# A change to a kernel

A Trainium2 kernel in raw Bass. Each change is traced through the code before it is run; then its result is given, and at the end why.

## The inputs

From the reference program:

~~~python
kernel_name = 'mk_cond_resid_d4_seqx_r4_0da226'
~~~

The reference program's inputs, by name, type and shape:

~~~text
x: float32 [2, 1024, 256]
cond_64: float32 [2, 64]
fside_16xSxS_0: float32 [16, 1024, 1024]
mask_BxS_bf1: bool [2, 1024]
mask_BxS_bk0: bool [2, 1024]
L0_cond_g_norm: float32 [256]
L0_cond_Wq: float32 [256, 1024]
L0_cond_Wkv: float32 [256, 128]
L0_cond_q_scale: float32 [64]
L0_cond_k_scale: float32 [64]
L0_cond_null_attn_bias: float32 [16]
L0_cond_w0: float32 [1, 256]
L0_cond_b0: float32 [256]
L0_cond_g0: float32 [256]
L0_cond_w1: float32 [256, 256]
L0_cond_b1: float32 [256]
L0_cond_g1: float32 [256]
L0_cond_w2: float32 [256, 16]
L0_cond_b2: float32 [16]
L0_cond_Wout: float32 [1024, 256]
L0_cond_g_out: float32 [256]
L1_cond_g_in: float32 [256]
L1_cond_null_attn_bias: float32 [16]
L1_cond_Wq: float32 [256, 1024]
L1_cond_Wkv: float32 [256, 128]
L1_cond_Wo: float32 [1024, 256]
L1_cond_g_out: float32 [256]
L2_cond_wt: float32 [8, 256]
L2_cond_wg: float32 [8, 64]
L2_cond_w_gate: float32 [8, 256, 128]
L2_cond_w_up: float32 [8, 256, 128]
L2_cond_w_down: float32 [8, 128, 256]
L2_cond_sw_gate: float32 [256, 256]
L2_cond_sw_up: float32 [256, 256]
L2_cond_sw_down: float32 [256, 256]
L3_cond_wt: float32 [8, 256]
L3_cond_wg: float32 [8, 64]
L3_cond_w_gate: float32 [8, 256, 128]
L3_cond_w_up: float32 [8, 256, 128]
L3_cond_w_down: float32 [8, 128, 256]
L3_cond_sw_gate: float32 [256, 256]
L3_cond_sw_up: float32 [256, 256]
L3_cond_sw_down: float32 [256, 256]
~~~

## The kernel

This version passes the check below. Parts that the changes do not touch are left out, as marked.

~~~python
import concourse.bass as bass
from concourse import mybir
from contextlib import ExitStack
F32 = mybir.dt.float32
F16 = mybir.dt.float16
I32 = mybir.dt.int32
U8 = mybir.dt.uint8
ALU = mybir.AluOpType
ACT = mybir.ActivationFunctionType
AX = mybir.AxisListType.X
P = 128
B, S, D = 2, 1024, 256
H, DH = 16, 64
INNER = H * DH
TILES = S // P
KC = D // P
HU = 4
# ... lines 18 to 20 left out
UW = HU * DH
E, M = 8, 128
# ... lines 23 to 27 left out
WS = 256.0
# ... lines 29 to 31 left out
TAB = S + P
# ... lines 33 to 43 left out
    def tile(self, n):
        return (n // (UNITS * HU)) % TILES
# ... lines 46 to 55 left out
def model(nc, a, out):
    plan = Plan()
    N = plan.steps
    ctx = ExitStack()
    with ctx:
# ... lines 61 to 76 left out
        v_s = [sb(f"v_s{i}", [P, B * TILES, 2, DH], F16) for i in range(2)]
        q_a = sb("q_a", [P, 2, HU * P], F16)
        q_b = sb("q_b", [P, 2, HU * P], F16)
        q_n = sb("q_n", [P, UW])
        q_sq = sb("q_sq", [P, UW])
        q_ss = sb("q_ss", [P, HU])
        q_r = sb("q_r", [P, HU])
        xt = sb("xt", [P, 2, 2, B, KC, P], F16)
        xn = sb("xn", [P, B, D])
        st6 = sb("st6", [P, B, 6])
        mv = sb("mv", [P, B, 2])
        rstd = sb("rstd", [P, B])
        k_d = sb("k_d", [P, B, 2 * DH])
        k_sq = sb("k_sq", [P, B, DH])
        k_ss = sb("k_ss", [P, B])
        k_r = sb("k_r", [P, B])
# ... lines 93 to 96 left out
        neg_null = sb("neg_null", [P, 2, HU])
# ... lines 98 to 106 left out
        ot_hi = sb("ot_hi", [P, UW], F16)
        ot_lo = sb("ot_lo", [P, UW], F16)
        y_acc = sb("y_acc", [P, B, D])
# ... lines 110 to 114 left out
        ident = sb("ident", [P, P])
        mhalf = sb("mhalf", [P, 16])
        k_scale = sb("k_scale", [P, DH])
# ... lines 118 to 124 left out
        kn_a = sb("kn_a", [P, 2], F16)
        kn_b = sb("kn_b", [P, 2], F16)
# ... lines 127 to 133 left out
        b2_sb = sb("b2_sb", [H, 1])
# ... lines 135 to 139 left out
        rh = moe_w[:, 0:2048].rearrange("p (k n) -> p k n", k=TILES)
        re = moe_w[:, 2048:4096].rearrange("p (k n) -> p k n", k=TILES)
        rht = moe_w[:, 4096:6144].rearrange("p (c k n) -> p c k n", c=KC, k=TILES)
        rvec = moe_w[:, 6144:7424].rearrange("p (v n) -> p v n", v=5)
        tab = biased[0:H, :, :].rearrange("p a n -> p (a n)")[:, 0:TAB]
# ... lines 145 to 173 left out
            at += size
        sc = [pb(f"sc{i}", [P, S]) for i in range(2)]
# ... lines 176 to 185 stand in the diff
                    x_st x_rs xn xt xt_hi xt_lo kv kv_act kv_r kv_d kv_v k_dup kt k_hi k_lo
                    d_null p_null denom r_den o_null o_raw o_n ot ot_hi ot_lo y y_acc
                    y_st y_rs y_n x_new""")
        f = sems("moe", """xt xt_hi xt_lo logit shifted exp comb gu tenth leaky h h_hi h_lo down y out""")
# ... lines 190 to 210 left out
        for i, pre in ((0, "L2_cond_"), (1, "L3_cond_")):
# ... lines 212 to 217 left out
            jobs.append(([(a[pre + "w_down"].rearrange("e m n -> m e n"), 0, (E, D))],
                         [(*ends("down"), 0, 2048)], None, 0))
            jobs.append(([(a[pre + "sw_gate"].rearrange("(k p) m -> p k m", p=P), 0, (KC, SM)),
                          (a[pre + "sw_up"].rearrange("(k p) m -> p k m", p=P), 512, (KC, SM)),
# ... lines 222 to 228 stand in the diff
            for hi, lo, at, size in ends_:
                step = min(PIECE, per) if gain is not None else PIECE
                for c in range(0, size, step):
                    w = min(step, size - c)
                    pieces.append((jn, hi[:, c:c + w], lo[:, c:c + w], at + c, w, gain,
                                   (at + c) // per if gain is not None else 0))
            job_end.append(len(pieces))
        stage_value = []
        so_far = [0, 0]
# ... lines 238 to 243 stand in the diff
            for src, at_, (c, n_) in jobs[jn][0]:
                eng.dma_start(stage[:, jn % 2, at_:at_ + c * n_].rearrange("p (c n) -> p c n", c=c),
                              src).then_inc(s_stage[jn % 2], 16)
# ... lines 247 to 262 left out
        NU = N // HU
        U0 = NU // 2
        STEP_N = UNITS * HU
# ... lines 266 to 268 left out
        def _(sp):
# ... lines 270 to 273 left out
            sp.dma_start(b2_sb[:, :], a["L0_cond_b2"].rearrange("(h a) -> h a", a=1)).then_inc(s_in["w2"], 16)
            load_job(sp, 2)
            sp.wait_ge(setup["tab"], 2)
            sp.wait_ge(setup["pad"], 1)
            for hg in range(HG):
                dst = bass.AP(table.tensor, hg * HU * P * (TAB + P), [[P * (TAB + P), HU], [TAB + P + 1, P], [1, TAB]])
                sp.dma_start(dst, tab[hg * HU:(hg + 1) * HU, :].unsqueeze(1).to_broadcast([HU, P, TAB]))\
                    .then_inc(table_in[hg], 16)
# ... lines 282 to 288 stand in the diff
                load_job(sp, jn)
            for ch in range(CHUNKS):
# ... lines 291 to 296 left out
        def _(pool):
            gp = nc.gpsimd
            chain = [0]
            def link(ins):
                chain[0] += 1
                ins.then_inc(pool_chain, 1)
                pool.wait_ge(pool_chain, chain[0])
            gp.memset(mhalf[:, :], -0.5).then_inc(setup["mhalf"], 1)
            link(gp.memset(ident[:, :], 0.0))
            gp.affine_select(out=ident[:, :], in_=ident[:, :], compare_op=ALU.not_equal, fill=1.0, base=0,
                             pattern=[[-1, P]], channel_multiplier=1).then_inc(setup["ident"], 1)
            link(gp.iota(rel_i[:, :], [[-P, TILES]], base=S - 1, channel_multiplier=-1))
            gp.tensor_copy(rel_f[:, :], rel_i[:, :]).then_inc(setup["rel"], 1)
            gp.memset(tab[:, S:TAB], NEG).then_inc(setup["pad"], 1)
            gp.memset(kn_b[:, :], 0.0).then_inc(setup["kn0"], 1)
            gp.memset(ones64[:, :], 1.0).then_inc(setup["ones"], 1)
# ... lines 313 to 322 left out
            def piece(n):
                jn, hi, lo, at_, w, gain, gc = pieces[n]
# ... lines 325 to 331 left out
                gp.tensor_tensor(lo, src, hi, ALU.subtract).then_inc(job_done, 1)
            split = [0]
# ... lines 334 to 337 left out
            def rel_rstd(r):
                pool.wait_ge(setup["stats"], r + 1)
                link(gp.tensor_scalar(r_rs[:, :], r_mv[:, :, 1], EPS, 0.0, ALU.add, ALU.add))
                gp.tensor_tensor(r_rs[:, :], r_rs[:, :], mhalf[:, 0:TILES], ALU.pow).then_inc(setup["rstd"], 1)
# ... lines 342 to 344 left out
            gp.tensor_scalar(null_r[:, :], null_r[:, :], 1e12, 1.0, ALU.min, ALU.mult).then_inc(setup["nrinv"], 1)
# ... lines 346 to 349 left out
            for n in range(FIRST, LAST):
                m, k = divmod(n, HU)
                for T in range(STEPS):
                    n0 = T * STEP_N
                    if n == n0 - 18:
                        pool.wait_ge(s["x_st"], T + 1)
# ... lines 356 to 362 stand in the diff
                    if n == n0 - 10 and T < TILES:
                        pool.wait_ge(s["kv_d"], T + 1)
                        gp.tensor_copy(k_d[:, :, DH:2 * DH], k_d[:, :, 0:DH]).then_inc(s["k_dup"], 1)
                if k == 1 and 1 <= m <= NU:
# ... lines 367 to 369 left out
                    if u >= 1:
                        pool.wait_ge(s["ot"], u)
# ... lines 372 to 384 stand in the diff
                if at_g == 0 and TILES * HG <= g < STEPS * HG:
                    t = (g // HG) % TILES
# ... lines 387 to 395 left out
                if k == 0 and 1 <= m <= NU:
# ... lines 397 to 400 left out
                    gp.tensor_tensor(denom[:, :], rows[:, u % 2, :], p_null[:, :], ALU.add).then_inc(s["denom"], 1)
# ... lines 402 to 406 left out
                for p_ in range(STEPS * B):
                    T, bt = divmod(p_, B)
                    mu = T * UNITS + (HG - 1) * B + bt
                    if n == HU * (mu + 2):
                        pool.wait_ge(s["y_st"], p_ + 1)
                        link(gp.tensor_scalar(y_rs[:, :], y_mv[:, 1:2], EPS, 0.0, ALU.add, ALU.add))
                        gp.tensor_tensor(y_rs[:, :], y_rs[:, :], mhalf[:, 0:1], ALU.pow).then_inc(s["y_rs"], 1)
                    if n == HU * (mu + 2) + 2:
                        pool.wait_ge(s["y_n"], p_ + 1)
# ... lines 416 to 422 stand in the diff
            for en in range(2 * CHUNKS * EB):
                if split[0] < len(pieces):
                    split_to(split[0] + 1)
# ... lines 426 to 429 left out
        def _(act):
            ac = nc.scalar
            for i, v in enumerate(("w0", "b0", "g0", "b1", "g1")):
                act.dma_start(rvec[:, i, :], bcast(a["L0_cond_" + v], D)).then_inc(s_in["rel"], 16)
            act.dma_start(k_scale[:, :], bcast(a["L0_cond_k_scale"], DH)).then_inc(s_in["head"], 16)
            act.dma_start(q_scale[:, :], bcast(a["L0_cond_q_scale"], DH)).then_inc(s_in["head"], 16)
            for i, pre in ((0, "L0_cond_"), (1, "L1_cond_")):
                act.dma_start(g_in[i][:, :], a[pre + ("g_norm" if i == 0 else "g_in")].rearrange("(k p) -> p k", p=P),
                              allow_slow_non_contiguous=True).then_inc(s_in["head"], 16)
                act.dma_start(g_out[i][:, :], bcast(a[pre + "g_out"], D)).then_inc(s_in["head"], 16)
                act.dma_start(null_b[i][:, :], bcast(a[pre + "null_attn_bias"], H)).then_inc(s_in["head"], 16)
# ... lines 441 to 451 left out
            act.wait_ge(setup["nt"], 1)
            ac.activation(kn_a[:, :], aux[:, 0:2 * P].rearrange("p (l n) -> p l n", l=2)[:, :, 0], ACT.Copy)\
# ... lines 454 to 466 stand in the diff
                    u = plan.unit(i)
                    act.wait_ge(s["biased"], i + 1)
                    if i >= 2:
                        act.wait_ge(s["pt"], plan.groups_done(i - 2))
                    if i % HU == 0 and u >= 2:
                        act.wait_ge(s["denom"], u - 1)
                    ac.activation(probs[:, i % 2, 0:w], biased[:, i % 2, 0:w], ACT.Exp,
                                  bias=neg_max[:, u % 2, i % HU:i % HU + 1], scale=-1.0,
                                  accum_out=rows[:, u % 2, i % HU:i % HU + 1]).then_inc(s["probs"], 1)
                if k == 3 and 0 <= m + 2 < NU:
                    u = m + 2
# ... lines 478 to 484 stand in the diff
                    if u >= 1:
                        act.wait_ge(s["o_null"], u)
                    ac.activation(p_null[:, :], d_null[:, :], ACT.Exp).then_inc(s["p_null"], 1)
                if k == 1 and 0 <= m + 2 < NU:
# ... lines 489 to 497 stand in the diff
                        layer, t = divmod(T, TILES)
                        if n == n0 - 16:
# ... lines 500 to 514 stand in the diff
                                                  scale=1.0 / WS).then_inc(s["kv_act"], 1)
                            ac.activation(v_s[layer][:, t::TILES, 0, :], kv_ps[:, :, DH:2 * DH], ACT.Copy, scale=1.0 / WS)\
                                .then_inc(s["kv_act"], 1)
# ... lines 518 to 529 stand in the diff
                        gi = now[j]
                        nb = plan.groups[gi][2]
                        act.wait_ge(s["pt"], gi + 1)
# ... lines 533 to 538 left out
            def x_hi(cn):
                for kc, bank in enumerate((op, aux)):
                    act.wait_ge(f["xt"], KC * cn + kc + 1)
                    if cn >= 2 and kc == 0:
                        act.wait_ge(f["gu"], EB * (cn - 1))
                    ac.activation(mx_hi[:, cn % 2, kc, :], bank[:, :], ACT.Copy).then_inc(f["xt_hi"], 1)
            def gate_exp(cn):
                act.wait_ge(f["shifted"], cn + 1)
                ac.activation(gl[1][:, :, :], gl[0][:, :, :], ACT.Exp).then_inc(f["exp"], 1)
# ... lines 548 to 564 left out
        def _(dve):
            ve = nc.vector
            chain = [0]
            def link(ins):
                chain[0] += 1
                ins.then_inc(dve_chain, 1)
                dve.wait_ge(dve_chain, chain[0])
# ... lines 572 to 584 left out
            ve.tensor_tensor(kn_b[0:DH, :], aux[0:DH, 0:2 * P].rearrange("p (l n) -> p l n", l=2)[:, :, 0],
                             kn_a[0:DH, :], ALU.subtract).then_inc(setup["nkb"], 1)
            dve.wait_ge(setup["mt"], 1)
# ... lines 588 to 596 left out
            last.then_inc(setup["cb"], 1)
            dve.wait_ge(setup["lg"], 1)
            ve.tensor_scalar(lg_half[:, :, :, :].rearrange("p l b e -> p (l b e)"), op[:, 64:96], 0.5, None, ALU.mult)\
                .then_inc(setup["lgh"], 1)
            dve.wait_ge(s_in["rel"], 5 * 16)
            dve.wait_ge(setup["rel"], 1)
            for k in range(TILES):
                last = ve.scalar_tensor_tensor(rh[:, k, :], rvec[:, 0, :], rel_f[:, k:k + 1], rvec[:, 1, :],
                                               ALU.mult, ALU.add)
            link(last)
            for r in range(2):
# ... lines 608 to 616 stand in the diff
                link(last)
                for k in range(TILES):
                    last = ve.bn_aggr(r_mv[:, k, :], r_st[:, k, :])
                last.then_inc(setup["stats"], 1)
                dve.wait_ge(setup["rstd"], r + 1)
                for k in range(TILES):
                    last = ve.tensor_scalar(rh[:, k, :], rh[:, k, :], r_mv[:, k, 0:1], r_rs[:, k:k + 1],
                                            ALU.subtract, ALU.mult)
# ... lines 625 to 641 stand in the diff
                    u = plan.unit(i)
                    g = i // (2 * HU)
# ... lines 644 to 646 left out
                    if i % HU == 0:
                        dve.wait_ge(s["null"], u + 1)
# ... lines 649 to 659 left out
                if k == 1 and 1 <= m <= NU:
                    u = m - 1
                    dve.wait_ge(s["denom"], u + 1)
                    ve.reciprocal(r_den[:, :], denom[:, :]).then_inc(s["r_den"], 1)
                    dve.wait_ge(s["o_null"], u + 1)
# ... lines 665 to 676 stand in the diff
                    tiles = [bt * TILES + t for bt in range(B)]
                    if n == n0 - 18:
# ... lines 679 to 686 left out
                    if n == n0 - 17:
                        dve.wait_ge(s["x_rs"], T + 1)
                        for bt in range(B):
# ... lines 690 to 711 stand in the diff
                    hg = (u % UNITS) // B
# ... lines 713 to 719 stand in the diff
                    for T in range(STEPS):
                        n0 = T * STEP_N
# ... lines 722 to 740 stand in the diff
                        dve.wait_ge(s["y"], u + 1)
                        if (u % UNITS) // B == 0:
# ... lines 743 to 753 stand in the diff
                    if j < len(now):
                        gi = now[j]
                        nb = plan.groups[gi][2]
                        dve.wait_ge(s["p_hi"], gi + 1)
                        ve.tensor_tensor(p_lo[:, gi % 4, 0:nb * P], tp[gi % 2][:, 0:nb * P],
                                         p_hi[:, gi % 4, 0:nb * P], ALU.subtract).then_inc(s["p_lo"], 1)
                    if j == 0:
                        small()
                if k == 1 and 0 <= m + 2 < U0:
                    u = m + 2
# ... lines 764 to 769 stand in the diff
                    if n == HU * (mu + 2):
                        dve.wait_ge(s["y_acc"], mu + 1)
                        link(ve.bn_stats(y_st[:, :], y_acc[:, bt, :]))
                        ve.bn_aggr(y_mv[:, :], y_st[:, :]).then_inc(s["y_st"], 1)
                    if n == HU * (mu + 2) + 1:
                        dve.wait_ge(s["y_rs"], p_ + 1)
                        ve.tensor_scalar(y_n[:, :], y_acc[:, bt, :], y_mv[:, 0:1], y_rs[:, 0:1],
                                         ALU.subtract, ALU.mult).then_inc(s["y_n"], 1)
            def x_lo(cn):
                for kc, bank in enumerate((op, aux)):
                    dve.wait_ge(f["xt_hi"], KC * cn + kc + 1)
                    ve.tensor_tensor(mx_lo[:, cn % 2, kc, :], bank[:, :], mx_hi[:, cn % 2, kc, :], ALU.subtract)\
                        .then_inc(f["xt_lo"], 1)
            def over_e(t_):
                return t_[:, :].unsqueeze(2).to_broadcast([P, CHUNK, E])
            def gate_shift(cn):
# ... lines 786 to 792 left out
                ve.tensor_tensor(gl[0][:, :, :], gl[2][:, :, :], over_e(gm[0]), ALU.subtract).then_inc(f["shifted"], 1)
# ... lines 794 to 854 left out
        def _(pe):
            te = nc.tensor
            def three(out_, l_hi, l_lo, r_hi, r_lo, first, last):
                te.matmul(out_, l_hi, r_hi, start=first, stop=False)
                te.matmul(out_, l_hi, r_lo, start=False, stop=False)
                return te.matmul(out_, l_lo, r_hi, start=False, stop=last)
# ... lines 861 to 867 left out
            for l in range(2):
                for kc in range(KC):
                    at_ = (l * KC + kc) * E
# ... lines 871 to 874 left out
            for l in range(2):
                for b in range(B):
                    at_ = 64 + (l * B + b) * E
                    last = te.matmul(op[:, at_:at_ + E], cond_b[:, b, :], wg_t[:, l, :], start=True, stop=True)
            last.then_inc(setup["lg"], 1)
            for r in range(2):
                pe.wait_ge(setup["h"], r + 1)
                for kc in range(KC):
                    for k in range(TILES):
                        last = te.transpose(sc[kc][:, k * P:(k + 1) * P], rh[:, k, kc * P:(kc + 1) * P], ident[:, :])
                    last.then_inc(setup["pt"], 1)
                pe.wait_ge(setup["t"], KC * (r + 1))
                if r == 0:
# ... lines 888 to 892 left out
                    last.then_inc(setup["mm"], 1)
                else:
                    pe.wait_ge(s_in["w2"], 2 * 16)
                    for i in range(2):
                        for kc in range(KC):
                            last = te.matmul(tp[i][0:H, :], w2_sb[:, kc, :],
# ... lines 899 to 909 stand in the diff
                bt = plan.unit(n) % B
                nk = plan.tile(n) + 1
                u = plan.unit(n)
                if gi == plan.first_group[n] and h == 0 and u >= 1:
                    pe.wait_ge(s["o_raw"], u)
                if gi == plan.first_group[n] and plan.unit(n) % UNITS == 0 and h == 0:
                    pe.wait_ge(s["kv_v"], plan.unit(n) // UNITS + 1)
                pe.wait_ge(s["p_lo"], gi + 1)
                o_h = op[:, h * DH:(h + 1) * DH]
                for jj in range(nb):
                    j = j0 + jj
                    v_hi = v_s[layer][:, bt * TILES + j, 0, :]
                    v_lo = v_s[layer][:, bt * TILES + j, 1, :]
                    cols = slice(jj * P, (jj + 1) * P)
                    last = three(o_h, p_hi[:, gi % 4, cols], p_lo[:, gi % 4, cols], v_hi, v_lo,
                                 j == 0, j == nk - 1)
# ... lines 926 to 931 stand in the diff
                    bt, h = u % B, i % HU
                    if i == 0:
                        pe.wait_ge(setup["penalty"], 2)
                        pe.wait_ge(setup["mm"], 3)
                    if h == 0:
                        pe.wait_ge(s["q_dup"], u + 1)
                        pe.wait_ge(s["q_lo"], u + 1)
                        if u % UNITS == 0:
                            pe.wait_ge(s["k_lo"], u // UNITS + 1)
                    if i >= 2:
# ... lines 942 to 947 stand in the diff
                        te.matmul(o_, q_a[:, u % 2, cols], k_a[layer][:, bt, c0:c0 + cw], start=True, stop=False)
                        last = te.matmul(o_, q_b[:, u % 2, cols], k_b[layer][:, bt, c0:c0 + cw],
                                         start=False, stop=True)
# ... lines 951 to 987 stand in the diff
                def small():
                    for T in range(STEPS):
# ... lines 990 to 1038 stand in the diff
                now, before = plan.at(n), plan.at(n - 1)
                for j in range(max(1, len(now), len(before))):
                    if j < len(now):
# ... lines 1042 to 1049 left out
                        last.then_inc(s["pt"], 1)
# ... lines 1051 to 1053 left out
                        small()
            def x_t(cn):
# ... lines 1056 to 1063 stand in the diff
                        if kc == 1:
                            pe.wait_ge(f["shifted"], cn)
# ... lines 1066 to 1070 left out
                    last.then_inc(f["xt"], 1)
            def logits(cn):
                layer = cn // CHUNKS
                pe.wait_ge(f["xt_lo"], KC * (cn + 1))
                for i_ in range(CHUNK):
                    cols = slice(i_ * P, (i_ + 1) * P)
# ... lines 1077 to 1098 left out
            def down(en):
# ... lines 1100 to 1107 left out
                for i_ in range(CHUNK):
                    if i_ % 2 == 0 and en >= 1:
                        pe.wait_ge(f["y"], CHUNK * (en - 1) + i_ + 2)
                    cols = slice(i_ * P, (i_ + 1) * P)
# ... lines 1112 to 1134 left out
    for name, value in inputs.items():
# ... lines 1136 to 1143 left out
~~~

## The check

Each version is built for the chip and then run in the instruction-level simulator with its race detector on. The run must end, and the outputs must be finite and agree with the reference within bounds. A version can fail by a data race, a semaphore race, a deadlock, NaN or inf, wrong values, a read of memory that it has not written, or a refusal by the build. The simulator fills memory that was never written with NaN and refuses most reads of bytes that still belong to an earlier tile.

## Change 1, to the kernel above

~~~diff
--- before.py
+++ after.py
@@ -176,10 +176,16 @@
         tp = [pb(f"tp{i}", [P, 512]) for i in range(2)]
         op = pb("op", [P, 512])
         aux = pb("aux", [P, 512])
+        def free_banks(n):
+            return n < N - 4 and all(plan.tile(max(i, 0)) < TILES // 2 for i in range(n + 1, n + 4))
+        def banks(n):
+            if free_banks(n):
+                return aux, sc[n // 2 % 2][:, 512:1024]
+            return aux, aux
         def sems(part, names):
             return {name: sem(part + "_" + name) for name in names.split()}
         setup = sems("setup", """mhalf ident rel kn0 place ones penalty big pad nss nrinv nkd nt nka nkb
-                    mt mtd cb lg lgh stats rstd z exp h pt t mm tab""")
+                    mt mtd cb lg lgh stats rstd z tanh h pt t mm tab""")
         s = sems("attn", """scores bias biased probs
                     pt p_hi p_lo pv
                     q_proj q_sq q_ss q_r q_nd q_na q_t q_hi q_lo q_dup q_null null
@@ -222,7 +228,7 @@
                           (a[pre + "sw_down"].rearrange("(k p) m -> p k m", p=P), 1024, (SM // P, D))],
                          [(*ends("sgate"), 0, 512), (*ends("sup"), 512, 512),
                           (*ends("sdown"), 1024, 512)], None, 0))
-        PIECE = 512
+        PIECE = 256
         pieces = []
         job_end = []
         for jn, (_, ends_, gain, per) in enumerate(jobs):
@@ -238,6 +244,10 @@
         for jn, (loads, *_rest) in enumerate(jobs):
             so_far[jn % 2] += 16 * len(loads)
             stage_value.append(so_far[jn % 2])
+        def kv_acts(T):
+            return 5 * min(T + 1, TILES) + 3 * max(0, T + 1 - TILES)
+        def load_at(jn):
+            return 4 * (jn - 3) + 1
         def load_job(eng, jn):
             if jn >= 2:
                 eng.wait_ge(job_done, job_end[jn - 2])
@@ -282,7 +292,7 @@
             n_jobs = 3
             for g in range(STEPS * HG):
                 load_bias(sp, g)
-                if n_jobs < 10 and g % 2 == 1:
+                if n_jobs < 10 and g == load_at(n_jobs):
                     load_job(sp, n_jobs)
                     n_jobs += 1
             for jn in range(n_jobs, len(jobs)):
@@ -356,7 +366,7 @@
                         link(gp.tensor_scalar(rstd[:, :], mv[:, :, 1], EPS, 0.0, ALU.add, ALU.add))
                         gp.tensor_tensor(rstd[:, :], rstd[:, :], mhalf[:, 0:B], ALU.pow).then_inc(s["x_rs"], 1)
                     if n == n0 - 12 and T < TILES:
-                        pool.wait_ge(s["kv_act"], 3 * (T + 1))
+                        pool.wait_ge(s["kv_act"], kv_acts(T))
                         link(gp.tensor_tensor(k_r[:, :], k_ss[:, :], mhalf[:, 0:B], ALU.pow))
                         gp.tensor_scalar(k_r[:, :], k_r[:, :], 1e12 / WS, 1.0, ALU.min, ALU.mult)\
                             .then_inc(s["kv_r"], 1)
@@ -372,13 +382,11 @@
                     gp.tensor_tensor(o_n[:, :, :], o_raw[:, :, :],
                                      r_den[:, :].unsqueeze(2).to_broadcast([P, HU, DH]), ALU.mult)\
                         .then_inc(s["o_n"], 1)
-                if k == 3 and 0 <= m + 2 < NU:
-                    u = m + 2
-                    pool.wait_ge(s["q_hi"], u + 1)
-                    gp.tensor_copy(q_a[0:DH, u % 2, :], q_b[0:DH, u % 2, :]).then_inc(s["q_dup"], 1)
                 if k == 1 and 0 <= m + 2 < U0:
                     u = m + 2
                     pool.wait_ge(s["q_ss"], u + 1)
+                    if u >= 1:
+                        pool.wait_ge(s["q_nd"], u)
                     link(gp.tensor_tensor(q_r[:, :], q_ss[:, :], mhalf[:, 0:HU], ALU.pow))
                     gp.tensor_scalar(q_r[:, :], q_r[:, :], 1e12 / WS, 1.0, ALU.min, ALU.mult).then_inc(s["q_r"], 1)
                 g, at_g = divmod(n + 8, 2 * HU)
@@ -416,7 +424,7 @@
                         link(gp.tensor_tensor(y_g[:, :], y_n[:, :], g_out[T // TILES][:, :], ALU.mult))
                         x_t = x[:, bt * TILES + T % TILES, :]
                         gp.tensor_tensor(x_t, x_t, y_g[:, :], ALU.add).then_inc(s["x_new"], 1)
-                if k == 1 and split[0] < job_end[9] and n >= 2 * HU * (2 * (pieces[split[0]][0] - 3) + 1):
+                if k == 2 and split[0] < job_end[9] and n >= 2 * HU * load_at(pieces[split[0]][0]):
                     split_to(split[0] + 1)
             split_to(job_end[9])
             pool.wait_ge(s["biased"], N)
@@ -454,13 +462,14 @@
                 .then_inc(setup["nka"], 1)
             for r in range(2):
                 act.wait_ge(setup["z"], r + 1)
-                ac.activation(re, rh, ACT.Exp, scale=-1.0).then_inc(setup["exp"], 1)
+                ac.activation(re, rh, ACT.Tanh, scale=0.5).then_inc(setup["tanh"], 1)
                 for kc in range(KC):
                     act.wait_ge(setup["pt"], KC * r + kc + 1)
                     ac.activation(rht[:, kc, :, :].rearrange("p k n -> p (k n)"), sc[kc][:, :], ACT.Copy)\
                         .then_inc(setup["t"], 1)
             for n in range(FIRST, LAST):
                 m, k = divmod(n, HU)
+                first, second = banks(n)
                 i = n + 1
                 if 0 <= i < N:
                     w = P * (plan.tile(i) + 1)
@@ -478,7 +487,9 @@
                     act.wait_ge(s["q_t"], u + 1)
                     if u >= 2:
                         act.wait_ge(s["scores"], HU * (u - 1))
-                    ac.activation(q_b[0:DH, u % 2, :], aux[0:DH, :], ACT.Copy).then_inc(s["q_hi"], 1)
+                    ac.activation(q_b[0:DH, u % 2, :], first[0:DH, :], ACT.Copy).then_inc(s["q_hi"], 1)
+                    act.wait_ge(s["q_hi"], u + 1)
+                    ac.activation(q_a[0:DH, u % 2, :], q_b[0:DH, u % 2, :], ACT.Copy).then_inc(s["q_dup"], 1)
                 if k == 0 and 1 <= m <= NU:
                     u = m - 1
                     act.wait_ge(s["d_null"], u + 1)
@@ -489,9 +500,11 @@
                     u = m + 2
                     act.wait_ge(s["q_proj"], u + 1)
                     if u < U0:
-                        ac.activation(q_sq[:, :], aux[:, 0:UW], ACT.Square).then_inc(s["q_sq"], 1)
-                    else:
-                        ac.activation(q_n[:, :], aux[:, 0:UW], ACT.Copy, scale=DH ** -0.5 / WS).then_inc(s["q_na"], 1)
+                        if u >= 1:
+                            act.wait_ge(s["q_ss"], u)
+                        ac.activation(q_sq[:, :], first[:, 0:UW], ACT.Square).then_inc(s["q_sq"], 1)
+                    ac.activation(q_n[:, :], first[:, 0:UW], ACT.Copy, scale=1.0 if u < U0 else DH ** -0.5 / WS)\
+                        .then_inc(s["q_na"], 1)
                 def small():
                     for T in range(STEPS):
                         n0 = T * STEP_N
@@ -500,15 +513,18 @@
                             act.wait_ge(s["xt"], T + 1)
                             if T >= 2:
                                 act.wait_ge(s["q_proj"], UNITS * (T - 1))
-                            ac.activation(xt[:, T % 2, 0, :, :, :].rearrange("p b c n -> p (b c n)"), aux[:, :], ACT.Copy)\
+                            ac.activation(xt[:, T % 2, 0, :, :, :].rearrange("p b c n -> p (b c n)"), second[:, :], ACT.Copy)\
                                 .then_inc(s["xt_hi"], 1)
                         if n == n0 - 12:
                             act.wait_ge(s["kv"], T + 1)
-                            kv_ps = aux[:, 0:B * 2 * DH].rearrange("p (b n) -> p b n", b=B)
+                            if T >= 1:
+                                act.wait_ge(s["kt"], T)
+                            kv_ps = second[:, 0:B * 2 * DH].rearrange("p (b n) -> p b n", b=B)
                             if layer == 0:
                                 for bt in range(B):
                                     ac.activation(k_sq[:, bt, :], kv_ps[:, bt, 0:DH], ACT.Square,
                                                   accum_out=k_ss[:, bt:bt + 1]).then_inc(s["kv_act"], 1)
+                                    ac.activation(k_d[:, bt, 0:DH], kv_ps[:, bt, 0:DH], ACT.Copy).then_inc(s["kv_act"], 1)
                             else:
                                 for i_ in range(2):
                                     ac.activation(k_d[:, :, i_ * DH:(i_ + 1) * DH], kv_ps[:, :, 0:DH], ACT.Copy,
@@ -518,12 +534,12 @@
                         if n == n0 - 8:
                             act.wait_ge(s["kt"], T + 1)
                             ac.activation(k_a[layer][:, :, t * P:(t + 1) * P],
-                                          aux[:, 0:B * P].rearrange("p (b n) -> p b n", b=B), ACT.Copy)\
+                                          second[:, 0:B * P].rearrange("p (b n) -> p b n", b=B), ACT.Copy)\
                                 .then_inc(s["k_hi"], 1)
                     if k == 2 and 0 <= m - 1 < NU:
                         u = m - 1
                         act.wait_ge(s["ot"], u + 1)
-                        ac.activation(ot_hi[:, :], aux[:, 0:UW], ACT.Copy).then_inc(s["ot_hi"], 1)
+                        ac.activation(ot_hi[:, :], second[:, 0:UW], ACT.Copy).then_inc(s["ot_hi"], 1)
                 now = plan.at(n)
                 for j in range(max(1, len(now))):
                     if j < len(now):
@@ -608,9 +624,10 @@
                 if r == 1:
                     dve.wait_ge(setup["mm"], 1)
                     for i in range(2):
-                        last = ve.tensor_tensor(rh[:, 4 * i:4 * i + 4, :],
-                                                sc[i][:, :].rearrange("p (k n) -> p k n", k=4),
-                                                rvec[:, 3, :].unsqueeze(1).to_broadcast([P, 4, D]), ALU.add)
+                        last = ve.scalar_tensor_tensor(rh[:, 4 * i:4 * i + 4, :],
+                                                       sc[i][:, :].rearrange("p (k n) -> p k n", k=4), 0.5,
+                                                       rvec[:, 3, :].unsqueeze(1).to_broadcast([P, 4, D]),
+                                                       ALU.mult, ALU.add)
                     link(last)
                 for k in range(TILES):
                     last = ve.bn_stats(r_st[:, k, :], rh[:, k, :])
@@ -625,17 +642,16 @@
                 link(last)
                 ve.tensor_tensor(rh, rh, rvec[:, 2 + 2 * r, :].unsqueeze(1).to_broadcast([P, TILES, D]), ALU.mult)\
                     .then_inc(setup["z"], 1)
-                dve.wait_ge(setup["exp"], r + 1)
-                link(ve.tensor_scalar(re, re, 1.0, None, ALU.add))
-                link(ve.reciprocal(re, re))
-                ve.tensor_tensor(rh, rh, re, ALU.mult).then_inc(setup["h"], 1)
+                dve.wait_ge(setup["tanh"], r + 1)
+                ve.scalar_tensor_tensor(rh, re, 1.0, rh, ALU.add, ALU.mult).then_inc(setup["h"], 1)
             for i in range(2):
                 dve.wait_ge(setup["mm"], 2 + i)
-                ve.tensor_scalar(tab[:, i * 512:(i + 1) * 512], tp[i][0:H, :], b2_sb[:, 0:1], None, ALU.add)\
+                ve.tensor_scalar(tab[:, i * 512:(i + 1) * 512], tp[i][0:H, :], 0.5, b2_sb[:, 0:1], ALU.mult, ALU.add)\
                     .then_inc(setup["tab"], 1)
             dve.wait_ge(s_in["x"], 16)
             for n in range(FIRST, LAST):
                 m, k = divmod(n, HU)
+                first, second = banks(n)
                 i = n + 2
                 if 0 <= i < N:
                     w = P * (plan.tile(i) + 1)
@@ -665,12 +681,6 @@
                     dve.wait_ge(s["pv"], plan.groups_done(n - 2))
                     ve.tensor_tensor(o_raw[:, :, :], op[:, 0:UW].rearrange("p (h d) -> p h d", h=HU),
                                      o_null[:, :, :], ALU.add).then_inc(s["o_raw"], 1)
-                if k == 2 and 0 <= m + 2 < U0:
-                    u = m + 2
-                    dve.wait_ge(s["q_r"], u + 1)
-                    ve.tensor_tensor(q_n[:, :].rearrange("p (h d) -> p h d", h=HU),
-                                     aux[:, 0:UW].rearrange("p (h d) -> p h d", h=HU),
-                                     q_r[:, :].unsqueeze(2).to_broadcast([P, HU, DH]), ALU.mult).then_inc(s["q_nd"], 1)
                 for T in range(STEPS):
                     n0 = T * STEP_N
                     layer, t = divmod(T, TILES)
@@ -690,22 +700,16 @@
                             last = ve.tensor_scalar(xn[:, bt, :], x[:, tiles[bt], :], mv[:, bt, 0:1],
                                                     rstd[:, bt:bt + 1], ALU.subtract, ALU.mult)
                         last.then_inc(s["xn"], 1)
-                    if n == n0 - 11:
-                        kv_ps = aux[:, 0:B * 2 * DH].rearrange("p (b n) -> p b n", b=B)
-                        dve.wait_ge(s["kv_act"], 3 * (T + 1))
-                        if layer == 0:
-                            dve.wait_ge(s["kv_r"], T + 1)
-                            for bt in range(B):
-                                last = ve.scalar_tensor_tensor(k_d[:, bt, 0:DH], kv_ps[:, bt, 0:DH],
-                                                               k_r[:, bt:bt + 1], k_scale[:, :], ALU.mult, ALU.mult)
-                            last.then_inc(s["kv_d"], 1)
-                        ve.scalar_tensor_tensor(v_s[layer][:, t::TILES, 1, :], kv_ps[:, :, DH:2 * DH], 1.0 / WS,
-                                                v_s[layer][:, t::TILES, 0, :], ALU.mult, ALU.subtract)\
-                            .then_inc(s["kv_v"], 1)
+                    if n == n0 - 11 and layer == 0:
+                        dve.wait_ge(s["kv_r"], T + 1)
+                        for bt in range(B):
+                            last = ve.scalar_tensor_tensor(k_d[:, bt, 0:DH], k_d[:, bt, 0:DH],
+                                                           k_r[:, bt:bt + 1], k_scale[:, :], ALU.mult, ALU.mult)
+                        last.then_inc(s["kv_d"], 1)
                 if k == 3 and 0 <= m + 2 < NU:
                     u = m + 2
                     dve.wait_ge(s["q_hi"], u + 1)
-                    ve.tensor_tensor(q_a[DH:P, u % 2, :], aux[0:DH, :], q_b[0:DH, u % 2, :], ALU.subtract)\
+                    ve.tensor_tensor(q_a[DH:P, u % 2, :], first[0:DH, :], q_b[0:DH, u % 2, :], ALU.subtract)\
                         .then_inc(s["q_lo"], 1)
                 if k == 0 and 0 <= m + 1 < NU:
                     u = m + 1
@@ -713,7 +717,7 @@
                     dve.wait_ge(s["q_null"], u + 1)
                     if u >= 2:
                         dve.wait_ge(s["d_null"], u - 1)
-                    ve.scalar_tensor_tensor(neg_null[:, u % 2, :], aux[:, 0:HU], -1.0,
+                    ve.scalar_tensor_tensor(neg_null[:, u % 2, :], first[:, 0:HU], -1.0,
                                             null_b[u // U0][:, hg * HU:(hg + 1) * HU], ALU.mult, ALU.subtract)\
                         .then_inc(s["null"], 1)
                 def small():
@@ -722,19 +726,25 @@
                         layer, t = divmod(T, TILES)
                         if n == n0 - 16:
                             dve.wait_ge(s["xt_hi"], T + 1)
-                            ve.tensor_tensor(xt[:, T % 2, 1, :, :, :].rearrange("p b c n -> p (b c n)"), aux[:, :],
+                            ve.tensor_tensor(xt[:, T % 2, 1, :, :, :].rearrange("p b c n -> p (b c n)"), second[:, :],
                                              xt[:, T % 2, 0, :, :, :].rearrange("p b c n -> p (b c n)"), ALU.subtract)\
                                 .then_inc(s["xt_lo"], 1)
+                        if n == n0 - 12:
+                            dve.wait_ge(s["kv_act"], kv_acts(T))
+                            kv_ps = second[:, 0:B * 2 * DH].rearrange("p (b n) -> p b n", b=B)
+                            ve.scalar_tensor_tensor(v_s[layer][:, t::TILES, 1, :], kv_ps[:, :, DH:2 * DH], 1.0 / WS,
+                                                    v_s[layer][:, t::TILES, 0, :], ALU.mult, ALU.subtract)\
+                                .then_inc(s["kv_v"], 1)
                         if n == n0 - 8:
                             dve.wait_ge(s["k_hi"], T + 1)
                             cols = slice(t * P, (t + 1) * P)
                             ve.tensor_tensor(k_b[layer][0:DH, :, cols],
-                                             aux[0:DH, 0:B * P].rearrange("p (b n) -> p b n", b=B),
+                                             second[0:DH, 0:B * P].rearrange("p (b n) -> p b n", b=B),
                                              k_a[layer][0:DH, :, cols], ALU.subtract).then_inc(s["k_lo"], 1)
                     if k == 2 and 0 <= m - 1 < NU:
                         u = m - 1
                         dve.wait_ge(s["ot_hi"], u + 1)
-                        ve.tensor_tensor(ot_lo[:, :], aux[:, 0:UW], ot_hi[:, :], ALU.subtract).then_inc(s["ot_lo"], 1)
+                        ve.tensor_tensor(ot_lo[:, :], second[:, 0:UW], ot_hi[:, :], ALU.subtract).then_inc(s["ot_lo"], 1)
                     if k == 3 and 0 <= m - 1 < NU:
                         u = m - 1
                         bt = u % B
@@ -743,11 +753,11 @@
                             T = u // UNITS
                             if T >= 1:
                                 dve.wait_ge(s["y_n"], B * (T - 1) + bt + 1)
-                            ve.tensor_scalar(y_acc[:, bt, :], aux[:, 0:D], 1.0 / WS, None, ALU.mult)\
+                            ve.tensor_scalar(y_acc[:, bt, :], second[:, 0:D], 1.0 / WS, None, ALU.mult)\
                                 .then_inc(s["y_acc"], 1)
                         else:
                             dve.wait_ge(s["y_acc"], u - 1)
-                            ve.scalar_tensor_tensor(y_acc[:, bt, :], aux[:, 0:D], 1.0 / WS, y_acc[:, bt, :],
+                            ve.scalar_tensor_tensor(y_acc[:, bt, :], second[:, 0:D], 1.0 / WS, y_acc[:, bt, :],
                                                     ALU.mult, ALU.add).then_inc(s["y_acc"], 1)
                 now = plan.at(n)
                 for j in range(max(1, len(now))):
@@ -764,6 +774,13 @@
                     dve.wait_ge(s["q_sq"], u + 1)
                     ve.reduce_sum(q_ss[:, :], q_sq[:, :].rearrange("p (h d) -> p h d", h=HU), AX)\
                         .then_inc(s["q_ss"], 1)
+                if k == 2 and 0 <= m + 2 < U0:
+                    u = m + 2
+                    dve.wait_ge(s["q_r"], u + 1)
+                    dve.wait_ge(s["q_na"], u + 1)
+                    q_h = q_n[:, :].rearrange("p (h d) -> p h d", h=HU)
+                    ve.tensor_tensor(q_h, q_h, q_r[:, :].unsqueeze(2).to_broadcast([P, HU, DH]), ALU.mult)\
+                        .then_inc(s["q_nd"], 1)
                 for p_ in range(STEPS * B):
                     T, bt = divmod(p_, B)
                     mu = T * UNITS + (HG - 1) * B + bt
@@ -899,11 +916,14 @@
                                              rht[:, kc, 4 * i:4 * i + 4, :].rearrange("p k n -> p (k n)"),
                                              start=(kc == 0), stop=(kc == KC - 1))
                         last.then_inc(setup["mm"], 1)
-            free = [(setup["nkb"], 1)]
-            def take_aux(*after):
-                for sem_, value in free:
+            free = {0: [], 1: [], 2: [(setup["nkb"], 1)]}
+            def release(b_):
+                for sem_, value in free[b_]:
                     pe.wait_ge(sem_, value)
-                free[:] = after
+            def take(second_, *after):
+                b_ = slot_n // 2 % 2 if second_ and free_banks(slot_n) else 2
+                release(b_)
+                free[b_] = after
             def pv(gi):
                 n, j0, nb = plan.groups[gi]
                 layer, h = plan.layer(n), n % HU
@@ -926,6 +946,8 @@
                 last.then_inc(s["pv"], 1)
             for n in range(FIRST, LAST):
                 m, k = divmod(n, HU)
+                slot_n = n
+                first, second = banks(n)
                 i = n + 3
                 if 0 <= i < N:
                     layer, t, u = plan.layer(i), plan.tile(i), plan.unit(i)
@@ -942,6 +964,9 @@
                         pe.wait_ge(s["biased"], i - 1)
                     cols = slice(h * P, (h + 1) * P)
                     w = P * (t + 1)
+                    if w > 512:
+                        release(i % 2)
+                        free[i % 2] = ()
                     for c0 in range(0, w, 512):
                         cw = min(512, w - c0)
                         o_ = sc[i % 2][:, c0:c0 + cw]
@@ -951,37 +976,38 @@
                     last.then_inc(s["scores"], 1)
                 if k == 3 and 0 <= m + 2 < NU:
                     u = m + 2
-                    take_aux((s["q_lo"], u + 1))
-                    if u >= U0:
-                        pe.wait_ge(s["q_na"], u - U0 + 1)
+                    take(False, (s["q_lo"], u + 1))
+                    pe.wait_ge(s["q_na"], u + 1)
+                    if u < U0:
+                        pe.wait_ge(s["q_nd"], u + 1)
                     for h in range(HU):
-                        last = te.transpose(aux[0:DH, h * P:(h + 1) * P], q_n[:, h * DH:(h + 1) * DH], ident[:, :])
+                        last = te.transpose(first[0:DH, h * P:(h + 1) * P], q_n[:, h * DH:(h + 1) * DH], ident[:, :])
                     last.then_inc(s["q_t"], 1)
                 if k == 0 and 0 <= m + 1 < NU:
                     u = m + 1
                     layer = u // U0
-                    take_aux((s["null"], u + 1))
+                    take(False, (s["null"], u + 1))
                     pe.wait_ge(s["q_dup"], u + 1)
                     if u == 0:
                         pe.wait_ge(setup["big"], 1)
                     for h in range(HU):
                         cols = slice(h * P, (h + 1) * P)
-                        te.matmul(aux[:, h:h + 1], q_a[:, u % 2, cols], kn_a[:, layer:layer + 1], start=True, stop=False)
-                        last = te.matmul(aux[:, h:h + 1], q_b[:, u % 2, cols], kn_b[:, layer:layer + 1],
+                        te.matmul(first[:, h:h + 1], q_a[:, u % 2, cols], kn_a[:, layer:layer + 1], start=True, stop=False)
+                        last = te.matmul(first[:, h:h + 1], q_b[:, u % 2, cols], kn_b[:, layer:layer + 1],
                                          start=False, stop=True)
                     last.then_inc(s["q_null"], 1)
                 if k == 1 and 0 <= m + 2 < NU:
                     u = m + 2
                     layer = u // U0
                     T, hg, bt = u // UNITS, (u % UNITS) // B, u % B
-                    take_aux((s["q_nd"], u + 1) if u < U0 else (s["q_na"], u - U0 + 1))
+                    take(False, (s["q_na"], u + 1), (s["q_sq"], min(u + 1, U0)))
                     if hg == 0:
                         pe.wait_ge(s["xt_lo"], T + 1)
                         if T % TILES == 0:
                             pe.wait_ge(job_done, job_end[3 * layer])
                     for kc in range(KC):
                         cols = slice(hg * UW, (hg + 1) * UW)
-                        last = three(aux[:, 0:UW], xt[:, T % 2, 0, bt, kc, :], xt[:, T % 2, 1, bt, kc, :],
+                        last = three(first[:, 0:UW], xt[:, T % 2, 0, bt, kc, :], xt[:, T % 2, 1, bt, kc, :],
                                      wq[layer][:, 0, kc, cols], wq[layer][:, 1, kc, cols],
                                      kc == 0, kc == KC - 1)
                     last.then_inc(s["q_proj"], 1)
@@ -990,49 +1016,49 @@
                         n0 = T * STEP_N
                         layer, t = divmod(T, TILES)
                         if n == n0 - 16:
-                            take_aux((s["xt_lo"], T + 1))
+                            take(True, (s["xt_lo"], T + 1))
                             pe.wait_ge(s["xn"], T + 1)
                             for bt in range(B):
                                 for kc in range(KC):
                                     at_ = (bt * KC + kc) * P
-                                    last = te.transpose(aux[:, at_:at_ + P], xn[:, bt, kc * P:(kc + 1) * P], ident[:, :])
+                                    last = te.transpose(second[:, at_:at_ + P], xn[:, bt, kc * P:(kc + 1) * P], ident[:, :])
                             last.then_inc(s["xt"], 1)
                         if n == n0 - 12:
-                            take_aux((s["kv_v"], T + 1))
+                            take(True, (s["kv_v"], T + 1))
                             pe.wait_ge(s["xt_lo"], T + 1)
                             if t == 0:
                                 pe.wait_ge(job_done, job_end[3 * layer + 1])
                             for bt in range(B):
                                 for kc in range(KC):
-                                    last = three(aux[:, bt * 2 * DH:(bt + 1) * 2 * DH],
+                                    last = three(second[:, bt * 2 * DH:(bt + 1) * 2 * DH],
                                                  xt[:, T % 2, 0, bt, kc, :], xt[:, T % 2, 1, bt, kc, :],
                                                  wkv[layer][:, 0, kc, :], wkv[layer][:, 1, kc, :],
                                                  kc == 0, kc == KC - 1)
                             last.then_inc(s["kv"], 1)
                         if n == n0 - 8:
-                            take_aux((s["k_lo"], T + 1))
+                            take(True, (s["k_lo"], T + 1))
                             if layer == 0:
                                 pe.wait_ge(s["k_dup"], T + 1)
                             for bt in range(B):
-                                last = te.transpose(aux[:, bt * P:(bt + 1) * P], k_d[:, bt, :], ident[:, :])
+                                last = te.transpose(second[:, bt * P:(bt + 1) * P], k_d[:, bt, :], ident[:, :])
                             last.then_inc(s["kt"], 1)
                     if k == 2 and 0 <= m - 1 < NU:
                         u = m - 1
-                        take_aux((s["ot_lo"], u + 1))
+                        take(True, (s["ot_lo"], u + 1))
                         pe.wait_ge(s["o_n"], u + 1)
                         o_f = o_n[:, :, :].rearrange("p h d -> p (h d)")
                         for cc in range(UW // P):
-                            last = te.transpose(aux[:, cc * P:(cc + 1) * P], o_f[:, cc * P:(cc + 1) * P], ident[:, :])
+                            last = te.transpose(second[:, cc * P:(cc + 1) * P], o_f[:, cc * P:(cc + 1) * P], ident[:, :])
                         last.then_inc(s["ot"], 1)
                     if k == 3 and 0 <= m - 1 < NU:
                         u = m - 1
                         layer, hg = u // U0, (u % UNITS) // B
-                        take_aux((s["y_acc"], u + 1))
+                        take(True, (s["y_acc"], u + 1))
                         if u % U0 == 0:
                             pe.wait_ge(job_done, job_end[3 * layer + 2])
                         for cc in range(UW // P):
                             rows_ = hg * (UW // P) + cc
-                            last = three(aux[:, 0:D], ot_hi[:, cc * P:(cc + 1) * P], ot_lo[:, cc * P:(cc + 1) * P],
+                            last = three(second[:, 0:D], ot_hi[:, cc * P:(cc + 1) * P], ot_lo[:, cc * P:(cc + 1) * P],
                                          wo[layer][:, 0, rows_, :], wo[layer][:, 1, rows_, :],
                                          cc == 0, cc == UW // P - 1)
                         last.then_inc(s["y"], 1)
@@ -1056,8 +1082,7 @@
                 ch = cn % CHUNKS
                 for kc, bank in enumerate((op, aux)):
                     if cn == 0:
-                        for sem_, value in free:
-                            pe.wait_ge(sem_, value)
+                        release(2)
                         pe.wait_ge(s["x_new"], STEPS * B)
                     else:
                         pe.wait_ge(f["xt_lo"], KC * (cn - 1) + kc + 1)
~~~

### Trace

1. The diff, hunk by hunk.
- Adds `free_banks` and `banks`: the second scratch becomes `sc[n//2%2][:, 512:1024]` in some slots. `setup["exp"]` becomes `tanh`.
- `PIECE` 512 to 256; `kv_acts`; `load_at`, with loads at g=1,5,...,25.
- Pool: `kv_act` wait value, `q_dup` removed, wait on `q_nd` before `q_r`, split at k==2.
- ACT: Tanh; `q_dup` copy; `q_na` for all units; raw K into `k_d`; `second` for xt, kv, kt, ot.
- DVE: 0.5 factors, one-instruction gate, `q_nd` on `q_n` in place and later in the slot, `k_d` in place, `kv_v` in `small`.
- PE: per-bank `free`, `release`, `take`; wide scores release their bank; `x_t` releases aux.

2. Gate arithmetic. z·sigmoid(z) = 0.5·z·(1+tanh(z/2)). `(re + 1.0) * rh` leaves twice that. For r=0, `sc*0.5 + rvec[3]` halves it after the matmul; for r=1, `tp*0.5 + b2_sb` does. Tanh waits `z`, DVE waits `tanh`, so ACT has finished reading `rh` before the in-place write. The second Tanh write of `re` follows `h`, then `mm`, then `z`=2. Closed.

3. Which slots are free? The loops give UNITS=8, HU=4, STEP_N=32, N=512, NU=128, U0=64. `free_banks(n)` needs tiles of n+1..n+3 below 4. It is true through n=124, false 125..254, true 255..380, false after. `sc` is 1024 fp32, two 2 KiB banks, so columns 512:1024 are a bank of their own. Scores with w≤512 stay in the other bank. The Trainium skill says collisions go by bank and quadrant, so a narrow biased read beside it does not collide.

4. Are wide scores still being read when a spare bank is taken? At n=255, scores i=258 is queued after `wait_ge(s["biased"], 257)`, so biased 0..256 have finished, including 255 in `sc[1]`. The y matmul into `sc[1]` comes later in that slot. Other direction: n=125 issues i=128, which releases bank 0; n=126 issues i=129, which releases bank 1. Bank 1's last user was y at n=123 (123//2=61, odd), and the release waits on `y_acc`. No later slot takes either until 255. Second round, 381 and 382, is the same.

5. First use of bank 0 is xt at n=-16 (-8 % 2 = 0) with `free[0]` empty. The setup transposes in `sc` are followed by PE's wait on `setup["t"]`=4, and the r=1 DVE read of `sc` precedes `h`=2, which PE also waited for. The bank is idle.

6. Did the single aux chain carry data dependencies now lost?
- ot then y: in the spare banks, slots 4m+2 and 4m+3 share n//2, so y's release waits `ot_lo`. The exception is 254 (aux) then 255 (`sc[1]`). There `take(False, ...)` for q_t at k==3 stands before `small()` and releases aux, whose list holds `ot_lo`. Closed by that line.
- kv at n0-12 and kt at n0-8: halves 16T-6 and 16T-4, both even, same bank, and both slots lie in one tile region. ot and y between them use odd halves. kt therefore waits `kv_v`, which follows all `kv_act`, so layer 1's `k_d` is ready. In aux regions the next take waits it.
- xt to kv and q_proj: an explicit `xt_lo` wait stays.
- q_null needs `q_lo`: held in `free[2]`, released by y or by its own take; `q_dup` is waited explicitly.

7. K counts. Layer 0 makes 2·2+1 = 5 increments per step, layer 1 makes 2+1 = 3. `kv_acts(0)`=5, `kv_acts(7)`=40, `kv_acts(8)`=43, `kv_acts(15)`=64. All come from ACT in order. DVE waits the full value before reading the V half, so ACT and DVE do not meet in the bank.

8. `k_d` in place: DVE first waits `kv_r`, which pool posts after the same `kv_act` count. The next ACT write waits `kt`≥T; kt waited `k_dup`, which waited `kv_d`. `k_ss`, `k_sq` and `k_r` are covered by that chain. Scaling happens once, by k_r with 1e12/WS clamp and `k_scale`; the norm and values match the former formula.

9. `q_n` and friends. ACT writes q_n for u after `q_proj`≥u+1. PE issued that projection after q_t of u-1, and matmuls complete in program order by the Trainium skill's TensorE page, so old `q_n` is consumed; that q_t had waited `q_nd`. Read back for u: DVE waits `q_na` and `q_r`, PE waits `q_na` and `q_nd`. At u=64 q_nd stops and PE asks only `q_na`=65, with increments from every unit. `q_sq` overwrite waits `q_ss`≥u; `q_r` overwrite waits `q_nd`≥u. The aux list `(q_na,u+1),(q_sq,min(u+1,64))` names both ACT reads, and 64 is q_sq's total.

10. `q_dup` on ACT: it waits its own `q_hi` before reading q_b. The WAR on `q_a[0:DH]` is covered by `scores`≥HU(u-1), and q_null of u-2 is earlier on PE than the awaited q_t. DVE writes partitions 64..127 only. The `q_dup` copy is an SBUF fp16 copy; legal.

11. Could the reordering block? Slot k=1: ACT q_sq, DVE q_ss, pool q_r; k=2: DVE small, then q_nd; k=3: PE q_t. DVE's small at k=2 waits `ot_hi`, which needs PE's k=2 ot, which needs pool's k=1 o_n. None looks forward to q_nd of the same unit. The new pool wait concerns unit u-1. ACT's `kt`≥T concerns a step 32 slots back. Bank releases name earlier uses of the bank. No cycle.

12. Weight pieces. A 2048-column job is now 8 pieces, one per 4 slots, 32 slots; `load_at` spaces jobs by 4·8=32 slots. Job 3 runs n=10..38, job 4 starts at 42. Job 9 starts near n=202 with 6 pieces. Layer 1 weights are needed near n=240 and later, after jobs 3 to 5. For the jobs that `load_at` spaces, `load_job(jn)` asks for job jn-2, already split. `job_end` is recomputed. The body of `piece` and of the late loop is left out; the printed counts use `job_end`, not a fixed number.

13. Tail: `x_t(0)` releases aux and waits every `x_new`; banks 0 and 1 were released by wide scores after 381. `free_banks` is false from n=508 on.

14. Weighing: no printed path leaves an unordered access, short count or cycle. The riskiest new access is y at n=255 into `sc[1]`, closed by the `biased` wait for data in the bank and by the q_t take for `ot_lo`. The forecast is that it passes; what remains uncertain is the unprinted piece code.

Verdict before the run: it passes the check (chance of passing: 84 in 100).

### Result

The version passed the check.

## Why change 1 passed

A near version deadlocked:

~~~text
DeadlockException: Deadlock detected!
simulate(): machine quiescent with 20 timeline(s) still parked — deadlock:
  core 0 I-17889: parked on SemWait { wait: SyncWait { sync_type: semaphore, id: 159, ant_name: Some("attn_kv_v"), wait_mode: sem_ge_imm, wait_value: Some(1), wait_reg: None }, receive_overhead_ns: 12 }
  core 0 I-3276: parked on SemWait { wait: SyncWait { sync_type: semaphore, id: 161, ant_name: Some("attn_kt"), wait_mode: sem_ge_imm, wait_value: Some(1), wait_reg: None }, receive_overhead_ns: 8 }
[cut]
~~~

From that version to this one:

~~~diff
--- before.py
+++ after.py
@@ -247,4 +247,6 @@
         def kv_acts(T):
             return 5 * min(T + 1, TILES) + 3 * max(0, T + 1 - TILES)
+        def load_at(jn):
+            return 4 * (jn - 3) + 1
         def load_job(eng, jn):
             if jn >= 2:
@@ -291,5 +293,5 @@
             for g in range(STEPS * HG):
                 load_bias(sp, g)
-                if n_jobs < 10 and g % 2 == 1:
+                if n_jobs < 10 and g == load_at(n_jobs):
                     load_job(sp, n_jobs)
                     n_jobs += 1
@@ -423,5 +425,5 @@
                         x_t = x[:, bt * TILES + T % TILES, :]
                         gp.tensor_tensor(x_t, x_t, y_g[:, :], ALU.add).then_inc(s["x_new"], 1)
-                if k == 2 and split[0] < job_end[9] and n >= 2 * HU * (2 * (pieces[split[0]][0] - 3) + 1):
+                if k == 2 and split[0] < job_end[9] and n >= 2 * HU * load_at(pieces[split[0]][0]):
                     split_to(split[0] + 1)
             split_to(job_end[9])
@@ -523,5 +525,5 @@
                                     ac.activation(k_sq[:, bt, :], kv_ps[:, bt, 0:DH], ACT.Square,
                                                   accum_out=k_ss[:, bt:bt + 1]).then_inc(s["kv_act"], 1)
-                                ac.activation(k_d[:, bt, 0:DH], kv_ps[:, bt, 0:DH], ACT.Copy).then_inc(s["kv_act"], 1)
+                                    ac.activation(k_d[:, bt, 0:DH], kv_ps[:, bt, 0:DH], ACT.Copy).then_inc(s["kv_act"], 1)
                             else:
                                 for i_ in range(2):
~~~

The easiest place to break is the new `kv_act` count. `kv_acts(T)` expects 5 increments per step in layer 0 and 3 in layer 1. Pool waits for that value before `k_r`, and DVE waits for it before it reads the V half and posts `kv_v`.

The line that keeps it right is `ac.activation(k_d[:, bt, 0:DH], kv_ps[:, bt, 0:DH], ACT.Copy).then_inc(s["kv_act"], 1)`, inside `for bt in range(B)`. The step then posts 2 squares, 2 K copies and 1 V copy: 5.

In the near version this line stood after the loop. It ran once, for `bt` = 1, so step 0 posted 4 while Pool and DVE waited for 5. `kv_v` never reached 1, and the `kv_v` release before the first `kt` transpose could not pass. ACT then waited at slot -8 for `kt` to reach 1, before it could start step 1 and post more increments. The message shows those two waits, `attn_kv_v` and `attn_kt`, each for value 1; likely they are the PE release and that ACT wait. The rule comes from the code: on a semaphore that each increment raises by 1, a `wait_ge` needs as many increments as its value.

The other risk, the borrowed `sc` halves, is held by the `biased` wait, by `release(i % 2)` before wide scores, and by the per-bank `free` lists.

The trace in hindsight. The forecast was right. Step 7 decided it: 2·2+1 = 5 and 2+1 = 3, giving `kv_acts` 5, 40, 43 and 64 for T = 0, 7, 8 and 15. Steps 3 to 6 carry the bank reuse, and their slot numbers recount correctly, including the exception at 254 and 255.



Step 12 partly rests on left-out lines: the body of `piece`, `load_bias`, and which job has 2048 columns or 6 pieces. The pass settles for the simulator that these lines work at this pace. It settles nothing about the chip, which was not run.

To carry over. When a change adds increments inside a loop and computes the wait values with a formula, count the increments by the loop level at which each line stands, for the first step and at the layer change. Then check that the producing engine can reach all the increments that the wait counts without anything that the waiting engine issues after that wait.
